# Router placement: running expert counts moved out of the choose step, and the last batch's place, put and count order rearranged on VectorE and TensorE

A Trainium2 kernel in raw Bass, reviewed for correctness before it was run.

## The reference

~~~python
import numpy as np
import jax
import jax.numpy as jnp
def _softmax(x, axis=-1):
    return jax.nn.softmax(x, axis=axis)
def _gelu(x):
    return jax.nn.gelu(x, approximate=True)
def _silu(x):
    return jax.nn.silu(x)
def _sigmoid(x):
    return jax.nn.sigmoid(x)
def _layernorm(x, axis=-1, eps=1e-05):
    m = jnp.mean(x, axis=axis, keepdims=True)
    v = jnp.var(x, axis=axis, keepdims=True)
    return (x - m) / jnp.sqrt(v + eps)
def _scatter_add(tgt, idx, src, axis=0):
    return tgt.at[idx].add(src)
def _segment_sum(src, seg, n):
    return jax.ops.segment_sum(src, seg, n)
kernel_name = 'mk_flamingo_gated_d2_seqx_r4_119c44'
def setup_inputs(seed: int=0):
    np.random.seed(seed)
    _w = jnp.asarray
    def _rec_inputs():
        import jax
        import jax.numpy as jnp
        _rk = jax.random.key(seed)
        x = -0.0003929 + 0.9999 * jax.random.normal(jax.random.fold_in(_rk, 1), (4, 512, 256), jnp.float32)
        _lenS = 512 - jax.random.randint(jax.random.fold_in(_rk, 7), (4,), 0, max(1, 512 // 4) + 1, jnp.int32)
        _lenS2 = 1601 - jax.random.randint(jax.random.fold_in(_rk, 8), (4,), 0, max(1, 1601 // 4) + 1, jnp.int32)
        _ctx_1024P = jax.random.normal(jax.random.fold_in(_rk, 11), (4, 16, 256), jnp.float32)
        _ctx_1024c = jax.random.dirichlet(jax.random.fold_in(_rk, 511), 0.3 * jnp.ones((16,), jnp.float32), (4, 1601))
        _ctx_1024t = jnp.einsum('bsk,bkd->bsd', _ctx_1024c, _ctx_1024P)
        _ctx_1024t = _ctx_1024t * jax.lax.rsqrt(jnp.mean(jnp.square(_ctx_1024t)) + 1e-12) * 0.953939
        ctx_1024 = 4.13588e-05 + 0.999923 * (_ctx_1024t + 0.3 * jax.random.normal(jax.random.fold_in(_rk, 611), (4, 1601, 256), jnp.float32))
        _g = jax.random.normal(jax.random.fold_in(_rk, 9001), (2, 2), jnp.float32)
        _g = jnp.sign(_g) * jnp.maximum(jnp.abs(_g), 1.0) + (_g == 0) * 1.0
        g_xattn = _g[0]
        g_ffn = _g[1]
        return (x, ctx_1024, g_xattn, g_ffn)
    x, ctx_1024, g_xattn, g_ffn = _rec_inputs()
    def _L0_xattn_setup():
        import jax, jax.numpy as jnp
        import numpy as np
        H = 256
        B = 8
        L_CHAR = 512
        L_SUB = 256
        def _linear(x, W, b):
            return jnp.einsum('blh,oh->blo', x, W) + b
        def _interp_linear(x, out_len):
            L_in = x.shape[1]
            pos = (jnp.arange(out_len, dtype=x.dtype) + 0.5) * (L_in / out_len) - 0.5
            pos = jnp.clip(pos, 0.0, L_in - 1)
            lo = jnp.floor(pos).astype(jnp.int32)
            hi = jnp.minimum(lo + 1, L_in - 1)
            w = (pos - lo.astype(x.dtype))[None, :, None]
            return x[:, lo] * (1 - w) + x[:, hi] * w
        key = jax.random.key(seed)
        ks = jax.random.split(key, 18)
        s = 0.02
        inp = {'char_emb': jax.random.normal(ks[0], (B, L_CHAR, H), jnp.float32), 'subword_emb': jax.random.normal(ks[1], (B, L_SUB, H), jnp.float32)}
        names = ['Wq_c', 'Wk_s', 'Wv_s', 'Wq_s', 'Wk_c', 'Wv_c']
        for i, n in enumerate(names):
            inp[n] = jax.random.normal(ks[2 + 2 * i], (H, H), jnp.float32) * s
            inp['b' + n[1:]] = jax.random.normal(ks[3 + 2 * i], (H,), jnp.float32) * s
        inp['Wg'] = jax.random.normal(ks[14], (H, 2 * H), jnp.float32) * s
        inp['bg'] = jax.random.normal(ks[15], (H,), jnp.float32) * s
        return inp
    _L0_xattn_all = _L0_xattn_setup()
    _L0_xattn_in = {k: v for k, v in _L0_xattn_all.items() if k in ('Wq_c', 'bq_c', 'Wk_s', 'bk_s', 'Wv_s', 'bv_s', 'Wq_s', 'bq_s', 'Wk_c', 'bk_c', 'Wv_c', 'bv_c', 'Wg', 'bg')}
    del _L0_xattn_all
    def _L0_ffn_setup():
        import jax, jax.numpy as jnp
        import numpy as np
        B, S, D = (2, 1024, 256)
        H = 1024
        E = 8
        K = 4
        key = jax.random.key(seed)
        kx, kr, ku, kd = jax.random.split(key, 4)
        x = jax.random.normal(kx, (B, S, D), dtype=jnp.float32)
        router_w = jax.random.normal(kr, (D, E), dtype=jnp.float32) / np.sqrt(D)
        up_w = jax.random.normal(ku, (E, D, H), dtype=jnp.float32) / np.sqrt(D)
        down_w = jax.random.normal(kd, (E, H, D), dtype=jnp.float32) / np.sqrt(H)
        return {'x': x, 'router_w': router_w, 'up_w': up_w, 'down_w': down_w}
    _L0_ffn_all = _L0_ffn_setup()
    _L0_ffn_in = {k: v for k, v in _L0_ffn_all.items() if k in ('router_w', 'up_w', 'down_w')}
    del _L0_ffn_all
    def _L1_xattn_setup():
        import jax, jax.numpy as jnp
        import numpy as np
        C = 256
        B, SQ, SKV = (4, 512, 512)
        key = jax.random.key(seed)
        ks = jax.random.split(key, 10)
        s = 1.0 / np.sqrt(C)
        return {'x': jax.random.normal(ks[0], (B, SQ, C), jnp.float32), 'content_embeddings': jax.random.normal(ks[1], (B, SKV, C), jnp.float32), 'Wq': jax.random.normal(ks[2], (C, C), jnp.float32) * s, 'bq': jnp.zeros((C,), jnp.float32), 'Wk': jax.random.normal(ks[3], (C, C), jnp.float32) * s, 'bk': jnp.zeros((C,), jnp.float32), 'Wv': jax.random.normal(ks[4], (C, C), jnp.float32) * s, 'bv': jnp.zeros((C,), jnp.float32), 'Wo': jax.random.normal(ks[5], (C, C), jnp.float32) * s, 'bo': jnp.zeros((C,), jnp.float32)}
    _L1_xattn_all = _L1_xattn_setup()
    _L1_xattn_in = {k: v for k, v in _L1_xattn_all.items() if k in ('Wq', 'bq', 'Wk', 'bk', 'Wv', 'bv', 'Wo', 'bo')}
    del _L1_xattn_all
    def _L1_ffn_setup():
        import jax, jax.numpy as jnp
        import numpy as np
        B, T, D = (2, 512, 256)
        E, K, FF = (8, 2, 1024)
        def _reference_tuple_inner(x, gate_w, gate_b, w1, b1, w2, b2):
            n_experts = w1.shape[0]
            gate_logits = x @ gate_w + gate_b
            topk_vals, topk_idx = jax.lax.top_k(gate_logits, K)
            topk_w = jax.nn.softmax(topk_vals, axis=-1)
            onehot = jax.nn.one_hot(topk_idx, n_experts, dtype=x.dtype)
            comb = jnp.sum(onehot * topk_w[..., None], axis=2)
            h = jax.nn.gelu(jnp.einsum('btd,edf->ebtf', x, w1) + b1[:, None, None, :], approximate=False)
            y = jnp.einsum('ebtf,efd->ebtd', h, w2) + b2[:, None, None, :]
            output = jnp.einsum('ebtd,bte->btd', y, comb)
            expert_counts = jnp.sum(onehot, axis=(0, 1, 2)).astype(jnp.float32)
            return (output, gate_logits, topk_idx, expert_counts)
        key = jax.random.key(seed)
        ks = jax.random.split(key, 4)
        scale = 0.02
        return {'x': jax.random.normal(ks[0], (B, T, D), jnp.float32), 'gate_w': jax.random.normal(ks[1], (D, E), jnp.float32) * scale, 'gate_b': jnp.zeros((E,), jnp.float32), 'w1': jax.random.normal(ks[2], (E, D, FF), jnp.float32) * scale, 'b1': jnp.zeros((E, FF), jnp.float32), 'w2': jax.random.normal(ks[3], (E, FF, D), jnp.float32) * scale, 'b2': jnp.zeros((E, D), jnp.float32)}
    _L1_ffn_all = _L1_ffn_setup()
    _L1_ffn_in = {k: v for k, v in _L1_ffn_all.items() if k in ('gate_w', 'gate_b', 'w1', 'b1', 'w2', 'b2')}
    del _L1_ffn_all
    return {'x': x, 'ctx_1024': ctx_1024, 'g_xattn': g_xattn, 'g_ffn': g_ffn, 'L0_xattn_Wq_c': _L0_xattn_in['Wq_c'], 'L0_xattn_bq_c': _L0_xattn_in['bq_c'], 'L0_xattn_Wk_s': _L0_xattn_in['Wk_s'], 'L0_xattn_bk_s': _L0_xattn_in['bk_s'], 'L0_xattn_Wv_s': _L0_xattn_in['Wv_s'], 'L0_xattn_bv_s': _L0_xattn_in['bv_s'], 'L0_xattn_Wq_s': _L0_xattn_in['Wq_s'], 'L0_xattn_bq_s': _L0_xattn_in['bq_s'], 'L0_xattn_Wk_c': _L0_xattn_in['Wk_c'], 'L0_xattn_bk_c': _L0_xattn_in['bk_c'], 'L0_xattn_Wv_c': _L0_xattn_in['Wv_c'], 'L0_xattn_bv_c': _L0_xattn_in['bv_c'], 'L0_xattn_Wg': _L0_xattn_in['Wg'], 'L0_xattn_bg': _L0_xattn_in['bg'], 'L0_ffn_router_w': _L0_ffn_in['router_w'], 'L0_ffn_up_w': _L0_ffn_in['up_w'], 'L0_ffn_down_w': _L0_ffn_in['down_w'], 'L1_xattn_Wq': _L1_xattn_in['Wq'], 'L1_xattn_bq': _L1_xattn_in['bq'], 'L1_xattn_Wk': _L1_xattn_in['Wk'], 'L1_xattn_bk': _L1_xattn_in['bk'], 'L1_xattn_Wv': _L1_xattn_in['Wv'], 'L1_xattn_bv': _L1_xattn_in['bv'], 'L1_xattn_Wo': _L1_xattn_in['Wo'], 'L1_xattn_bo': _L1_xattn_in['bo'], 'L1_ffn_gate_w': _L1_ffn_in['gate_w'], 'L1_ffn_gate_b': _L1_ffn_in['gate_b'], 'L1_ffn_w1': _L1_ffn_in['w1'], 'L1_ffn_b1': _L1_ffn_in['b1'], 'L1_ffn_w2': _L1_ffn_in['w2'], 'L1_ffn_b2': _L1_ffn_in['b2']}
def reference(x, ctx_1024, g_xattn, g_ffn, L0_xattn_Wq_c, L0_xattn_bq_c, L0_xattn_Wk_s, L0_xattn_bk_s, L0_xattn_Wv_s, L0_xattn_bv_s, L0_xattn_Wq_s, L0_xattn_bq_s, L0_xattn_Wk_c, L0_xattn_bk_c, L0_xattn_Wv_c, L0_xattn_bv_c, L0_xattn_Wg, L0_xattn_bg, L0_ffn_router_w, L0_ffn_up_w, L0_ffn_down_w, L1_xattn_Wq, L1_xattn_bq, L1_xattn_Wk, L1_xattn_bk, L1_xattn_Wv, L1_xattn_bv, L1_xattn_Wo, L1_xattn_bo, L1_ffn_gate_w, L1_ffn_gate_b, L1_ffn_w1, L1_ffn_b1, L1_ffn_w2, L1_ffn_b2):
    import jax
    import jax.numpy as jnp
    def _L0_xattn_ref(char_emb, subword_emb, Wq_c, bq_c, Wk_s, bk_s, Wv_s, bv_s, Wq_s, bq_s, Wk_c, bk_c, Wv_c, bv_c, Wg, bg):
        import jax, jax.numpy as jnp
        import numpy as np
        H = 256
        B = 8
        L_CHAR = 512
        L_SUB = 256
        def _linear(x, W, b):
            return jnp.einsum('blh,oh->blo', x, W) + b
        def _interp_linear(x, out_len):
            L_in = x.shape[1]
            pos = (jnp.arange(out_len, dtype=x.dtype) + 0.5) * (L_in / out_len) - 0.5
            pos = jnp.clip(pos, 0.0, L_in - 1)
            lo = jnp.floor(pos).astype(jnp.int32)
            hi = jnp.minimum(lo + 1, L_in - 1)
            w = (pos - lo.astype(x.dtype))[None, :, None]
            return x[:, lo] * (1 - w) + x[:, hi] * w
        h = char_emb.shape[-1]
        scale = 1.0 / jnp.sqrt(jnp.asarray(h, char_emb.dtype))
        Q_char = _linear(char_emb, Wq_c, bq_c)
        K_sub = _linear(subword_emb, Wk_s, bk_s)
        V_sub = _linear(subword_emb, Wv_s, bv_s)
        scores = jnp.einsum('bqh,bkh->bqk', Q_char, K_sub) * scale
        char2sub = jnp.einsum('bqk,bkh->bqh', jax.nn.softmax(scores, axis=-1), V_sub)
        Q_sub = _linear(subword_emb, Wq_s, bq_s)
        K_char = _linear(char_emb, Wk_c, bk_c)
        V_char = _linear(char_emb, Wv_c, bv_c)
        scores2 = jnp.einsum('bqh,bkh->bqk', Q_sub, K_char) * scale
        sub2char = jnp.einsum('bqk,bkh->bqh', jax.nn.softmax(scores2, axis=-1), V_char)
        L_char = char_emb.shape[1]
        if sub2char.shape[1] != L_char:
            sub2char = _interp_linear(sub2char, L_char)
        gate_in = jnp.concatenate([char2sub, sub2char], axis=-1)
        gate = jax.nn.sigmoid(jnp.einsum('blh,oh->blo', gate_in, Wg) + bg)
        return gate * char2sub + (1 - gate) * sub2char
    def _L0_ffn_ref(x, router_w, up_w, down_w):
        import jax, jax.numpy as jnp
        import numpy as np
        B, S, D = (2, 1024, 256)
        H = 1024
        E = 8
        K = 4
        router_logits = jnp.einsum('bsd,de->bse', x, router_w)
        routing_weights = jax.nn.softmax(router_logits, axis=-1)
        topk_weights, topk_indices = jax.lax.top_k(routing_weights, K)
        topk_weights = topk_weights / jnp.sum(topk_weights, axis=-1, keepdims=True)
        h = jnp.einsum('bsd,edh->bseh', x, up_w)
        h = jax.nn.gelu(h)
        expert_outputs = jnp.einsum('bseh,ehd->bsed', h, down_w)
        gathered = jnp.take_along_axis(expert_outputs, topk_indices[:, :, :, None], axis=2)
        output = jnp.sum(topk_weights[:, :, :, None] * gathered, axis=2)
        return output
    def _L1_xattn_ref(x, content_embeddings, Wq, bq, Wk, bk, Wv, bv, Wo, bo):
        import jax, jax.numpy as jnp
        import numpy as np
        C = 256
        B, SQ, SKV = (4, 512, 512)
        queries = x @ Wq.T + bq
        keys = content_embeddings @ Wk.T + bk
        values = content_embeddings @ Wv.T + bv
        scale = 1.0 / jnp.sqrt(jnp.asarray(C, x.dtype))
        scores = jnp.einsum('bqc,bkc->bqk', queries, keys) * scale
        attn = jax.nn.softmax(scores, axis=-1)
        attended = jnp.einsum('bqk,bkc->bqc', attn, values)
        out = x + attended
        return out @ Wo.T + bo
    def _L1_ffn_ref(x, gate_w, gate_b, w1, b1, w2, b2):
        import jax, jax.numpy as jnp
        import numpy as np
        B, T, D = (2, 512, 256)
        E, K, FF = (8, 2, 1024)
        def _reference_tuple_inner(x, gate_w, gate_b, w1, b1, w2, b2):
            n_experts = w1.shape[0]
            gate_logits = x @ gate_w + gate_b
            topk_vals, topk_idx = jax.lax.top_k(gate_logits, K)
            topk_w = jax.nn.softmax(topk_vals, axis=-1)
            onehot = jax.nn.one_hot(topk_idx, n_experts, dtype=x.dtype)
            comb = jnp.sum(onehot * topk_w[..., None], axis=2)
            h = jax.nn.gelu(jnp.einsum('btd,edf->ebtf', x, w1) + b1[:, None, None, :], approximate=False)
            y = jnp.einsum('ebtf,efd->ebtd', h, w2) + b2[:, None, None, :]
            output = jnp.einsum('ebtd,bte->btd', y, comb)
            expert_counts = jnp.sum(onehot, axis=(0, 1, 2)).astype(jnp.float32)
            return (output, gate_logits, topk_idx, expert_counts)
        return _reference_tuple_inner(x, gate_w, gate_b, w1, b1, w2, b2)[0]
    x = x + jnp.tanh(g_xattn[0]) * _L0_xattn_ref(_layernorm(x, axis=-1), ctx_1024, L0_xattn_Wq_c, L0_xattn_bq_c, L0_xattn_Wk_s, L0_xattn_bk_s, L0_xattn_Wv_s, L0_xattn_bv_s, L0_xattn_Wq_s, L0_xattn_bq_s, L0_xattn_Wk_c, L0_xattn_bk_c, L0_xattn_Wv_c, L0_xattn_bv_c, L0_xattn_Wg, L0_xattn_bg)
    x = x + jnp.tanh(g_ffn[0]) * _L0_ffn_ref(_layernorm(x, axis=-1), L0_ffn_router_w, L0_ffn_up_w, L0_ffn_down_w)
    x = x + jnp.tanh(g_xattn[1]) * _L1_xattn_ref(_layernorm(x, axis=-1), ctx_1024, L1_xattn_Wq, L1_xattn_bq, L1_xattn_Wk, L1_xattn_bk, L1_xattn_Wv, L1_xattn_bv, L1_xattn_Wo, L1_xattn_bo)
    x = x + jnp.tanh(g_ffn[1]) * _L1_ffn_ref(_layernorm(x, axis=-1), L1_ffn_gate_w, L1_ffn_gate_b, L1_ffn_w1, L1_ffn_b1, L1_ffn_w2, L1_ffn_b2)
    return x
_drawn_inputs = setup_inputs
def setup_inputs(seed=0):
    import zlib
    import numpy as np
    out = dict(_drawn_inputs(seed))
    spreads = {'g_ffn': (-1.0, 0.6),
     'L1_xattn_bq': (0.0, 0.58),
     'L1_xattn_bk': (0.0, 0.8),
     'L1_xattn_bv': (0.0, 0.1),
     'L1_xattn_bo': (0.0, 0.1),
     'L1_ffn_gate_b': (0.0, 0.29),
     'L1_ffn_b1': (0.0, 0.574),
     'L1_ffn_b2': (0.0, 0.1)}
    factors = {'L0_xattn_Wq_c': 8.0,
     'L0_xattn_bq_c': 8.0,
     'L0_xattn_Wk_s': 8.0,
     'L0_xattn_bk_s': 8.0,
     'L0_xattn_bv_s': 4.874,
     'L0_xattn_Wq_s': 8.0,
     'L0_xattn_bq_s': 8.0,
     'L0_xattn_Wk_c': 8.0,
     'L0_xattn_bk_c': 8.0,
     'L0_xattn_Wv_c': 6.549,
     'L0_xattn_bv_c': 4.949,
     'L0_xattn_Wg': 8.0,
     'L0_xattn_bg': 8.0}
    for name, (base, spread) in spreads.items():
        noise = np.random.default_rng([zlib.crc32(name.encode()), seed]).standard_normal(out[name].shape)
        drawn = base * np.exp(spread * noise) if base else spread * noise
        out[name] = jnp.asarray(drawn.astype(out[name].dtype))
    for name, factor in factors.items():
        out[name] = (out[name] * factor).astype(out[name].dtype)
    return out
~~~

## The kernel before

This version passed the check below.

Parts that the change does not touch are left out, as marked.

~~~python
from contextlib import ExitStack
import numpy as np
import concourse.bass as bass
from concourse import mybir
F32 = mybir.dt.float32
F16 = mybir.dt.float16
I32 = mybir.dt.int32
F32R = mybir.dt.float32r
ALU = mybir.AluOpType
ACT = mybir.ActivationFunctionType
AX = mybir.AxisListType
P = 128
BATCH, TOK, D = 4, 512, 256
CTX = 1601
KD = D // P
TT = TOK // P
NT = BATCH * TT
CHUNKS = 4
CW = 2 * -(-CTX // (2 * CHUNKS))
CTXP = CHUNKS * CW
CLAST = CTX - (CHUNKS - 1) * CW
CT = -(-CTX // P)
CREM = CTX - (CT - 1) * P
E, H = 8, 1024
HT = H // P
TOP = (4, 2)
EPS = 1e-5
SCALE = 1.0 / float(np.sqrt(np.float32(D)))
BLOCK = 256
BT = BLOCK // P
NB = BATCH * TOK // BLOCK
M = NB * BT
ROWS = BLOCK + BATCH * TOK
ROW = D + E
STAGE = 1024
HP = HT // 2
ACTS = 3
HOLD = (12884, 196)
EARLY = (3, 2)
ENDS = ((7, 6, 1, 2, 3, 5, 4), (7, 6, 5, 4, 1, 3, 2))
_COLS = [
# ... lines 42 to 46 left out
COL = {}
# ... lines 48 to 51 left out
NCOL = _at
PAIRED = COL["bk_s"][0], COL["router1"][1]
# ... lines 54 to 117 left out
def build(nc, t, out):
    ctx = ExitStack()
    with ctx:
        signals = []
        def signal(name):
            signals.append(Signal(ctx.enter_context(nc.semaphore(name))))
            return signals[-1]
        def sb(name, shape, dtype=F32, stack=ctx):
            return stack.enter_context(nc.sbuf_tensor(name, shape, dtype))
# ... lines 127 to 129 left out
        ps = ctx.enter_context(nc.psum_tensor("banks", [P, 8, 512], F32))
# ... lines 131 to 167 left out
        chosen = sb("chosen", [P, NT, E], F16)
        earlier = sb("earlier", [P, BATCH + 1, E], F16)
        lists = sb("lists", [P, E * M])
        tables = sb("onehot", [P, 2 * E * P], F16)
        shared = [tables[:, i * E * P:(i + 1) * E * P] for i in range(2)]
# ... lines 173 to 204 left out
        WQ, WK, WQS, WKC, WVC, WVS, WG = range(7)
        WV, WO = 2, 3
# ... lines 207 to 306 left out
        rows_d = [nc.dram_tensor(f"rows{i}", (ROWS, ROW), F32, kind="Internal").ap() for i in range(2)]
        acc_d = [nc.dram_tensor("residual0", (ROWS, D), F32, kind="Internal").ap(), out]
# ... lines 309 to 1126 left out
            rows = turned_into("r", layer, b)
            a = COL[f"router{layer}"][0] - PAIRED[0]
            for i in range(TT):
                for k in range(KD):
                    for part in rows:
                        mm = q.e.matmul(bank[:, 2 * E * i:2 * E * (i + 1)], part[:, k, i * P:(i + 1) * P],
                                        small_p[:, a + k * E:a + (k + 1) * E, :].rearrange("p e h -> p (e h)"),
                                        start=i == 0 and k == 0 and part is rows[0], stop=k == KD - 1, skip_group_check=True)
            mm.then_inc(*route_pe.mark(use))
        def before_this(layer, b):
            return (layer, b - 1) if b else (layer - 1, BATCH - 1)
        def scalar_choose(q, layer, b):
            q.wait_ge(*route_dve.of("shifted", layer, b))
            q.e.activation(logits[:, :, :], logits[:, :, :], ACT.Exp).then_inc(*route_act.mark(("exp", layer, b)))
        def chosen_of(b):
            return chosen[:, b * TT:(b + 1) * TT, :]
        def vector_choose(q, layer, b):
            use = ("choose", layer, b)
            lg = gen.of(use)[:, 0:TT * E * 2].rearrange("p (t e h) -> p t e h", t=TT, e=E)
            every = logits[:, :, :]
            q.wait_ge(*route_pe.of(*use))
            q.wait_ge(*route_pe.of("put", *before_this(layer, b), TT - 1))
            q.wait_ge(*route_dve.last())
            q.e.tensor_reduce(every, lg, AX.X, ALU.add).then_inc(*route_dve.mark(use))
            if layer:
                gb = col("gate_b").unsqueeze(1).to_broadcast([P, TT, E])
                q.wait_ge(*route_dve.last())
                q.e.tensor_tensor(every, every, gb, ALU.add).then_inc(*route_dve.mark())
            other = every.unsqueeze(2).to_broadcast([P, TT, E, E])
            own = every.unsqueeze(3).to_broadcast([P, TT, E, E])
            low_ = col("lower").rearrange("p (a b) -> p a b", a=E).unsqueeze(1).to_broadcast([P, TT, E, E])
            q.wait_ge(*route_dve.last())
            q.e.tensor_reduce(peak[:, :], every, AX.X, ALU.max).then_inc(*route_dve.mark())
            q.e.tensor_tensor(above, other, own, ALU.is_gt).then_inc(*route_dve.mark())
            q.e.tensor_tensor(same, other, own, ALU.is_equal).then_inc(*route_dve.mark())
            q.wait_ge(*route_dve.last())
            q.e.tensor_tensor(every, every, peak[:, :].unsqueeze(2).to_broadcast([P, TT, E]), ALU.subtract).then_inc(
                *route_dve.mark(("shifted", layer, b)))
            q.e.tensor_tensor(same, same, low_, ALU.mult).then_inc(*route_dve.mark())
            q.wait_ge(*route_dve.last())
            q.e.tensor_tensor(above, above, same, ALU.add).then_inc(*route_dve.mark())
            q.wait_ge(*route_dve.last())
            q.e.tensor_reduce(rank[:, :, :], above, AX.X, ALU.add).then_inc(*route_dve.mark())
            q.wait_ge(*route_dve.last())
            if b == 0:
                q.e.memset(earlier[:, 0, :], 0.0).then_inc(*route_dve.mark())
            q.e.tensor_scalar(chosen_of(b), rank[:, :, :], float(TOP[layer]), None, ALU.is_lt).then_inc(
                *route_dve.mark(("chosen", layer, b)))
            for i in range(TT):
                was, now = (earlier[:, b + (i > 0), :], earlier[:, b + 1, :])
                q.wait_ge(*route_dve.last())
                q.e.tensor_tensor(now, was, chosen[:, b * TT + i, :], ALU.add).then_inc(*route_dve.mark(("earlier", layer, b)))
        def vector_weigh(q, layer, b):
            every = logits[:, :, :]
            q.wait_ge(*route_act.of("exp", layer, b))
            q.wait_ge(*route_dve.last())
            q.e.tensor_tensor(every, every, chosen_of(b), ALU.mult).then_inc(*route_dve.mark())
            q.wait_ge(*route_dve.last())
            q.e.tensor_reduce(total[:, :], every, AX.X, ALU.add).then_inc(*route_dve.mark())
            q.wait_ge(*route_dve.last())
            q.e.reciprocal(total[:, :], total[:, :]).then_inc(*route_dve.mark())
            q.wait_ge(*route_dve.last())
            q.e.scalar_tensor_tensor(xn[:, :, D:ROW], every, tanh_g[:, 2 + layer:3 + layer],
                                     total[:, :].unsqueeze(2).to_broadcast([P, TT, E]), ALU.mult, ALU.mult).then_inc(
                *route_dve.mark(("weights", layer, b)))
        def sync_rows(q, layer, b):
            q.wait_ge(*applied.of("out", layer, b))
            q.wait_ge(*route_dve.of("weights", layer, b))
            dst = of_batch(rows_d[layer], b).rearrange("(t p) d -> p t d", p=P)
            q.e.dma_start(dst, xn).then_inc(*rows_out[layer].mark((layer, b), 16))
        def sync_residual(q, layer, b):
            q.wait_ge(*x_out.of(layer, b, "all"))
            dst = of_batch(acc_d[layer], b).rearrange("(t p) d -> p t d", p=P)
            q.e.dma_start(dst, x_tile(layer, b)[:, :, :]).then_inc(*residual_out[layer].mark((layer, b), 16))
        def tensor_place(q, layer, b):
            use = ("place", layer, b)
            bank, emptied = gen.take(use, route_dve, use)
            q.wait_ge(*emptied)
            if b == BATCH - 1:
                stay_busy(q, bank, 16)
            q.wait_ge(*half_in.of("half"))
            q.wait_ge(*route_dve.of("chosen", layer, b))
            q.e.matmul(bank[:, 0:TT * E], before, chosen_of(b).rearrange("p t e -> p (t e)"), start=True, stop=False,
                       skip_group_check=True)
            for i in range(TT):
                count = earlier[:, b, :] if i == 0 else chosen[:, b * TT + i - 1, :]
                mm = q.e.matmul(bank[:, i * E:TT * E].rearrange("p (t e) -> p t e", e=E), ones,
                                count.unsqueeze(1).to_broadcast([P, TT - i, E]), start=False, stop=i == TT - 1,
                                skip_group_check=True)
            if b == EARLY[layer] - 1:
                q.wait_ge(*route_dve.of("earlier", layer, b))
                mm = q.e.matmul(bank[:, TT * E:TT * E + E], ones, earlier[:, b + 1, :], start=False, stop=True,
                                skip_group_check=True)
            mm.then_inc(*route_pe.mark(use))
        def vector_skip(q, layer, b):
            taken = gen.of(("place", layer, b))[:, TT * E:TT * E + 1]
            q.wait_ge(*route_dve.last())
            q.e.tensor_scalar(skip_f[:, :], taken, col("token")[:, 0:1], -1.0, ALU.add, ALU.mult).then_inc(*route_dve.mark())
            q.wait_ge(*route_dve.last())
            q.e.tensor_scalar(skip_i[:, :], skip_f[:, :], float(BLOCK + P), None, ALU.add).then_inc(*route_dve.mark())
            q.wait_ge(*route_dve.last())
            q.e.tensor_scalar(skip_i[:, :], skip_i[:, :], P.bit_length() - 1, None, ALU.arith_shift_right).then_inc(*route_dve.mark())
            q.wait_ge(*route_dve.last())
            q.e.tensor_scalar(skip_h[:, :], skip_i[:, :], 0.0, None, ALU.max).then_inc(*route_dve.mark())
            q.wait_ge(*route_dve.last())
            sofar = earlier[:, b + 1, 0:1]
            q.e.tensor_tensor(sofar, sofar, skip_h[:, :], ALU.add).then_inc(*route_dve.mark(("place", layer, b)))
        def vector_early_list(q, layer):
            part = lists[:, 0:BT]
            q.wait_ge(*scored.of(layer, BATCH - 1, TT - 1))
            q.e.tensor_scalar(exp[layer].i_last[1], col("spare"), BLOCK - 1.0, None, ALU.add).then_inc(*handed.mark(("last", layer, -2)))
            q.wait_ge(*route_dve.last())
            q.e.scalar_tensor_tensor(spare_early[:, :], part, 0.0, col("spare"), ALU.is_equal, ALU.mult).then_inc(*route_dve.mark())
            q.wait_ge(*route_dve.last())
            q.e.scalar_tensor_tensor(list_i[:, 0:BT], part, BLOCK - 1.0, spare_early[:, :], ALU.add, ALU.add).then_inc(
                *route_dve.mark(("early", layer)))
        def vector_place(q, layer, b):
            vector_place_number(q, layer, b)
            vector_place_parts(q, layer, b)
        def vector_place_number(q, layer, b):
            use = ("place", layer, b)
            q.wait_ge(*route_pe.of(*use))
            q.e.scalar_tensor_tensor(place[:, :], gen.of(use)[:, 0:TT * E], 1.0, chosen_of(b).rearrange("p t e -> p (t e)"),
                                     ALU.add, ALU.mult).then_inc(*route_dve.mark(use))
        def vector_place_parts(q, layer, b):
            q.wait_ge(*route_dve.of("place", layer, b))
            q.e.tensor_scalar(place_i[:, :], place[:, :], -1.0, None, ALU.add).then_inc(*route_dve.mark())
# ... lines 1254 to 1266 left out
            if b == EARLY[layer] - 1:
                vector_skip(q, layer, b)
        def vector_mark(q, layer, b, i):
            q.wait_ge(*(route_pe.of("put", layer, b, i - 2) if i >= 2 else route_dve.last()))
            q.wait_ge(*route_dve.of("part", layer, b))
# ... lines 1272 to 1277 left out
        def tensor_put(q, layer, b, i):
            first = i - i % together(b)
            use = ("lists", layer, b, first)
            if i == first:
                bank, emptied = gen.take(use, route_dve, use)
# ... lines 1283 to 1293 left out
        def vector_put(q, layer, b, i):
            use = ("lists", layer, b, i)
            placed = gen.of(use)[:, 0:E * M]
            q.wait_ge(*route_pe.of("put", layer, b, i + together(b) - 1))
            q.wait_ge(*route_dve.last())
            if b == 0 and i == 0:
                q.e.tensor_copy(lists[:, :], placed).then_inc(*route_dve.mark(use))
            else:
                q.e.tensor_tensor(lists[:, :], lists[:, :], placed, ALU.add).then_inc(*route_dve.mark(use))
        def tensor_count(q, layer):
            use = ("count", layer)
            bank, emptied = gen.take(use, route_dve, use)
            q.wait_ge(*emptied)
            q.wait_ge(*route_dve.of("earlier", layer, BATCH - 1))
            q.e.matmul(bank[:, 0:E], ones, earlier[:, BATCH, :], start=True, stop=True, skip_group_check=True).then_inc(
                *route_pe.mark(use))
        def vector_count(q, layer):
# ... lines 1311 to 1314 left out
        def vector_finish_lists(q, layer):
            q.wait_ge(*route_dve.last())
            spare = col("spare").unsqueeze(1).to_broadcast([P, E * NB - 1, BT])
            others, filled = lists[:, BT:], place3[:, BT:]
            q.e.scalar_tensor_tensor(filled.rearrange("p (a t) -> p a t", t=BT), others.rearrange("p (a t) -> p a t", t=BT),
                                     0.0, spare, ALU.is_equal, ALU.mult).then_inc(*route_dve.mark())
# ... lines 1321 to 1503 left out
        def vector_attention_0(q):
            pieces = context(0, 0)
            vector_zeros(q)
            vector_start(q)
            vector_measure(q, "in", 0, 0)
            convert(q, "d", [("w", 0, 0)])
            convert(q, "d", pieces[0:3])
            vector_fold(q, 0)
            vector_turn_x(q, "xl", 0, 0)
            convert(q, "d", [pieces[3], ("w", 0, 1), pieces[4]])
            vector_queries(q, 0, 0)
            vector_bias(q, 0, 0)
            convert(q, "d", pieces[5:8])
            for b in range(BATCH):
                more = b + 1 < BATCH
                for i in range(TT + 2):
                    if 1 <= i <= TT:
                        vector_turn_probs(q, 0, b, i - 1)
                    if i < TT:
                        vector_scores(q, 0, b, i)
                    if i >= 2:
                        vector_turn_mix(q, 0, b, i - 2)
                    if i == 0:
                        if b:
                            vector_turn_out(q, b - 1)
                            vector_back_keys(q, b)
                            vector_back_row(q, b)
                            vector_measure(q, "out", 0, b - 1)
                            convert(q, "d", context(0, b)[6:8])
                        else:
                            vector_fold_back(q)
                    elif i == 1:
                        if b == 0:
                            vector_back_keys(q, b)
                            vector_back_row(q, b)
                            convert(q, "d", [("w", 0, 2)])
                            vector_second_biases(q)
                        picks_free(q, b, 0)
                        convert(q, "d", [("pick", b, 0)])
                    elif i == 2:
                        if b:
                            vector_turn_x(q, "r", 0, b - 1)
                        if more:
                            vector_measure(q, "in", 0, b + 1)
                    elif i == 3:
                        if b:
                            vector_choose(q, 0, b - 1)
                    elif i == 4:
                        if b:
                            vector_weigh(q, 0, b - 1)
                            vector_place(q, 0, b - 1)
                        vector_back_scores(q, b, 0, 0)
                        vector_back_scores(q, b, 0, 1)
                        if b:
                            vector_mark(q, 0, b - 1, 0)
                    elif i == 5:
                        vector_back_scores(q, b, 0, 2)
                        if b:
                            vector_mark(q, 0, b - 1, 1)
                        vector_back_scores(q, b, 0, 3)
                        picks_free(q, b, 1)
                        convert(q, "d", [("pick", b, 1)])
                        vector_back_sums(q, b, 0, 0, TT)
                    if 1 <= i <= TT:
                        vector_mix(q, 0, b, i - 1)
                pieces = context(0, b + 1) if more else []
                if more:
                    vector_turn_x(q, "xl", 0, b + 1)
                if b:
                    vector_put(q, 0, b - 1, 0)
                convert(q, "d", pieces[0:1])
                for i in range(TT):
                    vector_back_scores(q, b, 1, i)
                    if i == 1:
                        vector_back_sums(q, b, 1, 0, 2)
                        convert(q, "d", pieces[1:2])
                vector_back_sums(q, b, 1, 2, 2)
                for i in range(TT):
                    vector_back_finish(q, b, i)
                if more:
                    vector_queries(q, 0, b + 1)
                convert(q, "d", pieces[2:3])
                if b:
                    vector_mark(q, 0, b - 1, 2)
                    vector_mark(q, 0, b - 1, 3)
                convert(q, "d", pieces[3:4])
                if not more:
                    convert(q, "d", [quarter(0, 0, 0), quarter(0, 0, 1)])
                if b:
                    vector_put(q, 0, b - 1, 2)
                if not more:
                    vector_early_list(q, 0)
# ... lines 1596 to 1644 left out
        LAST = BATCH * TT
# ... lines 1646 to 1738 left out
                    if more:
                        scalar_queries(q, 1, b + 1)
                elif i == 3 and more:
                    q.wait_ge(*scored.of(1, b, TT - 1))
                    convert(q, "a", columns_of(b + 1))
                if 1 <= t <= LAST:
                    scalar_mix(q, 1, *of_tile(t - 1))
                if i == 0:
                    for piece in rows_of(b)[0:2] if b else []:
                        q.wait_ge(*mixed_up.of(1, b - 1, TT - 1, piece[3]))
                        convert(q, "a", [piece])
        def vector_attention_1(q):
            vector_measure(q, "in", 1, 0)
            vector_fold(q, 1)
            vector_turn_x(q, "xl", 1, 0)
            vector_queries(q, 1, 0)
            vector_bias(q, 1, 0)
            vector_wide(q)
            vector_measure(q, "in", 1, 1)
            for t in range(LAST + 2):
                b, i = of_tile(t)
                more = b + 1 < BATCH
                if 1 <= t <= LAST:
                    vector_turn_probs(q, 1, *of_tile(t - 1))
                if 2 <= b < BATCH and i == 3:
                    vector_mark(q, 1, b - 2, 0)
                    vector_mark(q, 1, b - 2, 1)
                mix_first = b >= 2 and i < 2
                if mix_first:
                    vector_turn_mix(q, 1, *of_tile(t - 2))
                if t < LAST:
                    vector_scores(q, 1, b, i)
                if t >= 2 and not mix_first:
                    vector_turn_mix(q, 1, *of_tile(t - 2))
                if t == 0:
                    vector_fold_output(q)
                if i == 0:
                    if b >= 3:
                        vector_put(q, 1, b - 3, 2)
                    if b == BATCH:
                        vector_early_list(q, 1)
                        convert(q, "d", [quarter(1, 0, 0), quarter(1, 0, 1)])
                    if b >= 2:
                        vector_choose(q, 1, b - 2)
                elif i == 1:
                    convert(q, "d", rows_of(b) if b else [])
                    if b == BATCH:
                        vector_turn_block(q, 1, 0, 0)
                        vector_place_parts(q, 1, b - 2)
                        vector_mark(q, 1, b - 2, 0)
                        vector_mark(q, 1, b - 2, 1)
                        convert(q, "d", [quarter(1, 0, 2)])
                    elif b >= 2:
                        vector_weigh(q, 1, b - 2)
                        vector_place(q, 1, b - 2)
                    if b:
                        vector_output(q, b - 1)
                        vector_measure(q, "out", 1, b - 1)
                    if b == BATCH:
                        vector_put(q, 1, b - 2, 0)
                        vector_mark(q, 1, b - 2, 2)
                        vector_mark(q, 1, b - 2, 3)
                        vector_low(q, 1, 0, 0, 0)
                        vector_low(q, 1, 0, 0, 1)
                        convert(q, "d", [quarter(1, 0, 3)])
                    if more:
                        vector_turn_x(q, "xl", 1, b + 1)
                elif i == 2:
                    if b:
                        vector_turn_x(q, "r", 1, b - 1)
                    if b + 2 < BATCH:
                        vector_measure(q, "in", 1, b + 2)
                    if more:
                        vector_queries(q, 1, b + 1)
                elif i == 3:
                    if more:
                        vector_bias(q, 1, b + 1)
                    if b >= 2:
                        vector_put(q, 1, b - 2, 0)
                    convert(q, "d", columns_of(b + 1))
                    if b >= 2:
                        vector_mark(q, 1, b - 2, 2)
                        vector_mark(q, 1, b - 2, 3)
                if 1 <= t <= LAST:
                    vector_mix(q, 1, *of_tile(t - 1))
                if t == LAST:
                    vector_weigh(q, 1, b - 2)
                    vector_place_number(q, 1, b - 2)
        def gpsimd_attention_1(q):
# ... lines 1828 to 1954 left out
                    tensor_turn_block(q, layer, e, j + 1)
                if h == 2 and j == always(e) and e + 1 < E:
                    tensor_turn_block(q, layer, e + 1, 0)
        def tensor_block(q, layer, e, j):
            n = numbered(e, j)
            if j and n > 1:
                for f in range(HT):
                    tensor_down(q, layer, n - 1, e, f)
            tensor_ups(q, layer, e, j, range(HP))
        def tensor_end(q, layer, e, j, before_):
            up, turned, down = [s.count - c for s, c in zip((up_done, turned_block, down_done), before_)]
            for f in range(HT):
                tensor_down(q, layer, numbered(e, j) - 1, e, f, (up, turned, down - HP))
        def tensor_expert(q, layer, e):
            own, at = [up_done, turned_block, down_done], {}
            held = count_of(q, layer, e)
            for j in range(always(e), NB):
                if j + 1 < NB:
                    told = q.far_branch(held, BLOCK * (j + 1))
                tensor_block(q, layer, e, j)
                if j + 1 < NB:
                    at[j + 1] = [s.count for s in own], dict(q.passed)
                    q.e.br_cmp(q.e.to_reg(held), BLOCK * (j + 1), on_true=f"end_{layer}_{e}_{j + 1}",
                               on_false=f"block_{layer}_{e}_{j + 1}", comp_op="IS_LE").branch_hint(told)
                    q.go_on_at(f"block_{layer}_{e}_{j + 1}")
            for f in range(HT):
                tensor_down(q, layer, numbered(e, NB - 1), e, f)
            q.e.br(f"after_{layer}_{e}")
            for j in ENDS[layer]:
                if j in at:
                    q.go_on_at(f"end_{layer}_{e}_{j}")
                    before_, q.passed = at[j][0], dict(at[j][1])
                    tensor_end(q, layer, e, j, before_)
                    q.e.br(f"after_{layer}_{e}")
            q.passed = dict(at[always(e) + 1][1])
            q.go_on_at(f"after_{layer}_{e}")
        def tensor_experts(q, layer):
            b = BATCH - 1
            if layer:
                tensor_put(q, 1, b - 1, 2)
                tensor_put(q, 1, b - 1, 3)
            tensor_turn_x(q, "r", layer, b)
            tensor_find(q, layer, b)
            tensor_place(q, layer, b)
            tensor_count(q, layer)
            for i in range(TT):
                tensor_put(q, layer, b, i)
            for f in range(HT):
                if f == HT - 1:
                    tensor_turn_block(q, layer, 0, 1)
                tensor_down(q, layer, 0, 0, f)
            for e in range(E):
                tensor_expert(q, layer, e)
        gelu = (ACT.Gelu_apprx_tanh, ACT.Gelu)
        def earlier_use(n, h, uses):
            return divmod(n * HP + h - uses, HP)
        def scalar_turn_block(q, layer, e, j):
            n = numbered(e, j)
            q.wait_ge(*turned_block.of(layer, n))
            q.wait_ge(*up_done.of(layer, in_columns(e, j), HP - 1))
            q.e.activation(block_xt(layer, e, j)[0], x_bank(j).rearrange("p (k t) -> p k t", k=KD), ACT.Copy).then_inc(
                *block_hi.mark((layer, n)))
        def scalar_y(q, layer, n, w):
            m = exp[layer]
            q.wait_ge(*down_done.of(layer, n, HP - 1))
            q.wait_ge(*handed.of("w", layer, n))
            q.wait_ge(*added.of(layer, n - 1))
            for i in range(BT):
                q.e.activation(m.y[:, i, :], y_bank[:, i * D:(i + 1) * D], ACT.Copy, scale=w[:, i:i + 1]).then_inc(
                    *y_out.mark((layer, n)))
        def scalar_pair(q, layer, e, j, h):
            m, n = exp[layer], numbered(e, j)
            a = m.act[(n * HP + h) % ACTS]
            q.wait_ge(*up_done.of(layer, n, h))
            q.wait_ge(*hidden_lo.of(layer, *earlier_use(n, h, ACTS)))
            src = up_ring.of((layer, n, h))
            if layer == 0:
                q.e.activation(a, src, gelu[0]).then_inc(*activated.mark((layer, n, h)))
            else:
                for f in range(2):
                    c = slice(f * BLOCK, (f + 1) * BLOCK)
                    q.e.activation(a[:, c], src[:, c], gelu[1], bias=col("b1", e * HT + 2 * h + f)).then_inc(
                        *activated.mark((layer, n, h)))
            q.wait_ge(*activated.last())
            q.wait_ge(*down_done.of(layer, n - 1, h))
            q.e.activation(m.hidden[h][0], a, ACT.Copy).then_inc(*hidden_hi.mark((layer, n, h)))
        def scalar_block(q, layer, e, j):
            m, n = exp[layer], numbered(e, j)
            if j == 0 and e + 1 < E:
                q.wait_ge(*up_done.of(layer, n - 1, HP - 1))
                convert(q, "a", [quarter(layer, e + 1, x) for x in range(KD)])
            scalar_y(q, layer, n - 1, weights_of_before(m, e, j))
# ... lines 2047 to 2084 left out
        def vector_low(q, layer, e, j, h):
            m, n = exp[layer], numbered(e, j)
            hi, lo = m.hidden[h]
            q.wait_ge(*hidden_hi.of(layer, n, h))
            q.e.tensor_tensor(lo, m.act[(n * HP + h) % ACTS], f32(hi), ALU.subtract).then_inc(*hidden_lo.mark((layer, n, h)))
        def vector_block(q, layer, e, j):
            m, n = exp[layer], numbered(e, j)
            more = j == 0 and e + 1 < E
            if more:
                convert(q, "d", [quarter(layer, e + 1, x) for x in range(KD)])
            if j == 0:
                convert(q, "d", ahead(layer, e - 1))
            for h in range(HP):
                vector_low(q, layer, e, j, h)
                if h == (1 if j else 0) and j + 1 < NB:
                    vector_turn_block(q, layer, e, j + 1)
                if h == 1:
                    vector_keep_last(q, layer, e, j)
                if h == 2 and j == always(e) and e + 1 < E:
                    vector_turn_block(q, layer, e + 1, 0)
                if more and h != 1:
                    q.wait_ge(*down_done.of(layer, n - 1, HP - 1))
                if more and h == 0:
                    high_part(q, quarter(layer, e + 1, KD))
                elif more and h == 2:
                    low_part(q, quarter(layer, e + 1, KD))
                elif more and h == 3:
                    convert(q, "d", [quarter(layer, e + 1, KD + 1)])
        def vector_own(q):
            q.wait_ge(*mixed_up.of(1, BATCH - 1, TT - 1, 3))
            q.e.tensor_copy(exp[1].own, col("own")[0:2 * E, :].unsqueeze(2).to_broadcast([2 * E, E, P])).then_inc(
                *set_up.mark("own"))
        def vector_experts(q, layer):
            b, own = BATCH - 1, [block_lo, hidden_lo, handed]
            if layer:
                vector_own(q)
                vector_put(q, 1, b - 1, 2)
            vector_turn_x(q, "r", layer, b)
            vector_low(q, layer, 0, 0, 2)
            vector_low(q, layer, 0, 0, 3)
            vector_choose(q, layer, b)
            vector_weigh(q, layer, b)
            vector_place(q, layer, b)
            vector_mark(q, layer, b, 0)
            vector_count(q, layer)
            for i in range(1, TT):
                vector_mark(q, layer, b, i)
            vector_put(q, layer, b, 0)
            vector_finish_lists(q, layer)
            q.wait_ge(*rows_out[layer].of(layer, b))
            q.wait_ge(*residual_out[layer].of(layer, b))
            convert(q, "d", [quarter(layer, 1, x) for x in range(KD)])
            vector_turn_block(q, layer, 0, 1)
            vector_keep_last(q, layer, 0, 0)
            convert(q, "d", [quarter(layer, 1, x) for x in range(KD, 4)])
            for e in range(E):
                if e:
                    vector_block(q, layer, e, 0)
                blocks(q, layer, own, e, vector_block)
        others_begun, adds_begun = [0, 0], [0]
        def gpsimd_gather(q, layer, e, j):
            g, there = block_rows(layer, e, j), other_in[j % 2] if j > 1 else second_in if j else first_in
            q.wait_ge(*turned_block.of(layer, in_place(e, j)))
            q.wait_ge(*handed.of("w", layer, in_place(e, j)))
            if j in (2, 3) and (layer or e):
                q.e.wait_ge(there.sem, q.e.snap(others_begun[j % 2]))
                q.e.nop().then_inc(*rested.mark())
            known = BLOCK + EARLY[layer] * TOK if (e, j) == (0, 0) else ROWS
            for i in range(BT):
                o = e * M + j * BT + i
                q.e.indirect_dma_start(out=g[:, i, :], out_offset=None, in_=rows_d[layer][0:known, :],
                                       in_offset=bass.IndirectOffsetOnAxis(ap=list_i[:, o:o + 1], axis=0)).then_inc(
                    *there.mark((layer, e, j), 16))
            if j > 1:
                q.e.reg_add(others_begun[j % 2], others_begun[j % 2], 16 * BT)
        def gpsimd_there(q, layer, e, j):
            q.e.wait_ge(other_in[j % 2].sem, q.e.snap(others_begun[j % 2]))
            q.e.nop().then_inc(*other_there.mark((layer, e, j)))
        def gpsimd_add(q, layer, e, j):
            m, n = exp[layer], numbered(e, j)
            q.wait_ge(*y_out.of(layer, n - 1))
            if j == 0:
                q.wait_ge(*handed.of("last", layer, n - 1))
            for i in range(BT):
                o = e * M + (j - 1) * BT + i
                at = list_i[:, o:o + 1] if j else m.i_last[(e - 1) % 2][:, i:i + 1]
                q.e.indirect_dma_start(out=acc_d[layer], out_offset=bass.IndirectOffsetOnAxis(ap=at, axis=0),
                                       in_=m.y[:, i, :], in_offset=None, compute_op=ALU.add).then_inc(*adding.mark(None, 16))
            q.e.reg_add(adds_begun[0], adds_begun[0], 16 * BT)
        def gpsimd_added(q, layer, n):
# ... lines 2175 to 2324 left out
def kernel(**inputs):
# ... lines 2326 to 2372 left out
    a["half"] = np.concatenate([np.triu(np.ones((P, P)), 1), np.ones((P, P)), np.tile(np.arange(P), (P, 1)),
                                np.tile(np.arange(M), (P, 1))], axis=1).astype(np.float16)
    nc = _bacc.Bacc("TRN2", target_bir_lowering=False, num_devices=1)
    arrays, handles = {}, {}
    for name, v in a.items():
        v = np.ascontiguousarray(v)
        arrays[f"in_{name}"] = v
        handles[name] = nc.dram_tensor(f"in_{name}", v.shape, mybir.dt.from_np(v.dtype), kind="ExternalInput").ap()
    out = nc.dram_tensor("out_x", (ROWS, D), F32, kind="ExternalOutput").ap()
# ... lines 2382 to 2385 left out
~~~

## The change

For the last batch of each layer, the path from the routing choice to the slot lists is critical. The four chained adds that build `earlier` are not needed for that batch's own placement, so they move from `vector_choose` into `vector_earlier`. In the expert phase `vector_earlier` runs after the first one-hot table has been handed over. TensorE then issues the first list matmul before the expert count, and it waits for the lists to be read out of PSUM before it starts the down projections.

~~~diff
--- before.py
+++ after.py
@@ -1167,12 +1167,13 @@
             q.e.tensor_tensor(above, above, same, ALU.add).then_inc(*route_dve.mark())
             q.wait_ge(*route_dve.last())
             q.e.tensor_reduce(rank[:, :, :], above, AX.X, ALU.add).then_inc(*route_dve.mark())
             q.wait_ge(*route_dve.last())
-            if b == 0:
-                q.e.memset(earlier[:, 0, :], 0.0).then_inc(*route_dve.mark())
             q.e.tensor_scalar(chosen_of(b), rank[:, :, :], float(TOP[layer]), None, ALU.is_lt).then_inc(
                 *route_dve.mark(("chosen", layer, b)))
+        def vector_earlier(q, layer, b):
+            if b == 0:
+                q.e.memset(earlier[:, 0, :], 0.0).then_inc(*route_dve.mark(("earlier", layer, -1)))
             for i in range(TT):
                 was, now = (earlier[:, b + (i > 0), :], earlier[:, b + 1, :])
                 q.wait_ge(*route_dve.last())
                 q.e.tensor_tensor(now, was, chosen[:, b * TT + i, :], ALU.add).then_inc(*route_dve.mark(("earlier", layer, b)))
@@ -1205,8 +1206,9 @@
             if b == BATCH - 1:
                 stay_busy(q, bank, 16)
             q.wait_ge(*half_in.of("half"))
             q.wait_ge(*route_dve.of("chosen", layer, b))
+            q.wait_ge(*route_dve.of("earlier", layer, b - 1))
             q.e.matmul(bank[:, 0:TT * E], before, chosen_of(b).rearrange("p t e -> p (t e)"), start=True, stop=False,
                        skip_group_check=True)
             for i in range(TT):
                 count = earlier[:, b, :] if i == 0 else chosen[:, b * TT + i - 1, :]
@@ -1547,8 +1549,9 @@
                             vector_measure(q, "in", 0, b + 1)
                     elif i == 3:
                         if b:
                             vector_choose(q, 0, b - 1)
+                            vector_earlier(q, 0, b - 1)
                     elif i == 4:
                         if b:
                             vector_weigh(q, 0, b - 1)
                             vector_place(q, 0, b - 1)
@@ -1779,8 +1782,9 @@
                         vector_early_list(q, 1)
                         convert(q, "d", [quarter(1, 0, 0), quarter(1, 0, 1)])
                     if b >= 2:
                         vector_choose(q, 1, b - 2)
+                        vector_earlier(q, 1, b - 2)
                 elif i == 1:
                     convert(q, "d", rows_of(b) if b else [])
                     if b == BATCH:
                         vector_turn_block(q, 1, 0, 0)
@@ -1995,11 +1999,13 @@
                 tensor_put(q, 1, b - 1, 3)
             tensor_turn_x(q, "r", layer, b)
             tensor_find(q, layer, b)
             tensor_place(q, layer, b)
-            tensor_count(q, layer)
             for i in range(TT):
                 tensor_put(q, layer, b, i)
+                if i == 0:
+                    tensor_count(q, layer)
+            q.wait_ge(*route_dve.of("lists", layer, b, 0))
             for f in range(HT):
                 if f == HT - 1:
                     tensor_turn_block(q, layer, 0, 1)
                 tensor_down(q, layer, 0, 0, f)
@@ -2125,10 +2131,12 @@
             vector_choose(q, layer, b)
             vector_weigh(q, layer, b)
             vector_place(q, layer, b)
             vector_mark(q, layer, b, 0)
+            vector_earlier(q, layer, b)
+            vector_mark(q, layer, b, 1)
             vector_count(q, layer)
-            for i in range(1, TT):
+            for i in range(2, TT):
                 vector_mark(q, layer, b, i)
             vector_put(q, layer, b, 0)
             vector_finish_lists(q, layer)
             q.wait_ge(*rows_out[layer].of(layer, b))
~~~

## The check

The check is the build for the chip, then a run in the instruction-level simulator with its race detector on. The run must end, and the outputs must be finite and agree with the reference within bounds. The ways it can end:

A. it passes
B. a data race: two accesses to the same memory (SBUF, PSUM or DRAM) that nothing orders, a PSUM bank conflict among them
C. a semaphore race: a wait that different increments can meet, or an increment or clear that is not ordered with a wait and can change what the wait sees
D. deadlock or hang: instructions wait on each other for ever, whether the build finds the cycle, the simulator stops, or the run times out
E. NaN or inf turns up in an output or on the way
F. wrong values: finite, but they differ from the reference by more than the check allows
G. a read of memory that was never written or still holds another tile's data, or an access out of bounds
H. the build refuses the kernel: no space, an operand or instruction that the hardware rules do not allow, or a check of the builder such as low-precision accumulation
I. the chip stops the program with an error

## The review, before the run

**`earlier`, row 0.** The memset used to precede the `chosen` mark, so waiting for `chosen` covered it. It now follows that mark. `tensor_place` reads `earlier[:, 0, :]` for b = 0, and the new `q.wait_ge(*route_dve.of("earlier", layer, b - 1))` names key `("earlier", layer, -1)`. The memset marks exactly that key in each layer. Its count is one above `chosen`, so an earlier satisfied wait cannot swallow it.

**`earlier`, rows 1 to 4.** Row b is written by `vector_earlier(b-1)`, which VectorE runs before `chosen(b)` in every phase. Layer 0 calls choose then earlier for batches 0, 1, 2 at `i == 3`. Layer 1 calls them at `i == 0` for b-2 = 0, 1, 2. Batch 3 is in `vector_experts`. All eight pairs are present.

**In-place skip.** `vector_skip` rewrites `earlier[:, b + 1, 0:1]` after the `earlier` mark, for b = 2 in layer 0 and b = 1 in layer 1. The next reader on TensorE, `tensor_place(b+1)`, also waits for `chosen(b+1)`, which is later on the same counter. The early-batch matmul that reads row b+1 still has its own wait. Batch 3 never skips, so running `vector_place` before `vector_earlier` there changes nothing.

**VectorE hazards.** Each add in `vector_earlier` follows `q.wait_ge(*route_dve.last())`. `vector_weigh` also waits on `last()`, which now covers `chosen`. `vector_mark(1)` waits on `last()` too, now the final `earlier` add. The memset has no wait directly before it. It shares no bytes with the `chosen` operation, and older accesses to row 0 are already ordered.

**Deadlock in the expert phase.**
- TensorE runs place, put 0, count, puts 1 to 3, then the lists wait.
- VectorE runs choose, weigh, place, mark 0, earlier, mark 1, count, marks 2 and 3, put.
- Put 0 needs mark 0, and count needs earlier(3), which does not wait for count.
- Put 1 needs mark 1, issued before VectorE waits for count.
- Mark 2 needs put 0 and mark 3 needs put 1.
- `vector_put` needs put 3, already issued when TensorE reaches the lists wait.

No cycle follows from these edges. The puts already depended on the Exp result, so the lists wait adds no dependence on ScalarE.

**PSUM banks; the least trusted place.** `tensor_count` now takes a `gen` bank while the lists group is still open across four puts. For the last batch `vector_experts` calls `vector_put` only for index 0, so all four puts share one bank. If `gen` had one bank, count would wait for `lists` to be emptied, which waits for put 3, which sits behind count. That would hang.

The ring size is not shown. The added `route_dve.of("lists", layer, b, 0)` wait points to at least two banks, one of them reused by the down or turn stage. Formerly count would sit in the reused bank, and passing put 1 implied it had been read. With the order swapped, lists would sit there, so a wait becomes necessary. That wait also covers count, because `vector_count` precedes `vector_put` on VectorE. With two banks, lists would replace choose and count would replace place, both already read.

With a different bank, count's `start=True` cannot clear the lists group's written bits; the Trainium skill's PSUM page limits that clearing to one bank. The later puts look up their bank by key, so an intervening take should not move them.

**Ring position afterwards.** Each layer still makes the same number of takes; only two neighbours are exchanged. Later `gen` users obtain the previous holder's wait from `take`.

**Other checks.** The one-hot tables alternate as before, guarded by the put waits. Counts include batch 3 because `tensor_count` still waits for `("earlier", layer, BATCH - 1)`. Shapes, dtypes and arithmetic do not change, so numerics match the passing version.

Chances: A 86%, B 4%, C 1%, D 5%, E 0.5%, F 1.5%, G 1%, H 0.5%, I 0.5%.

Forecast: A.

## The result

The version passed the check. It also gave the right result on a Trainium2 chip.

## An earlier try

An earlier version of this change failed with a data race:

~~~text
PsumBankConflict: PSUM bank conflict (core 0): DVE READ(banks) and the earlier PE WRITE(banks) both use PSUM bank 6, partitions 0-31, and nothing orders them: the earlier instruction is PE instruction #2470 and engine DVE is only synchronized with PE instructions through #2452. Two engines may not access one 2048-byte PSUM bank within the same 32-partition quadrant at the same time, reads included and whether or not their bytes overlap (here partitions 0-127 on PE and 0-127 on DVE): the bank is one single-ported RAM per partition and the hardware does not arbitrate. On trn2 the NEFF runs to completion and NRT reports TRAINIUM_NC_ERROR_TYPE_PSUM_COLLISION (NRT_EXEC_COMPLETED_WITH_ERR, code 1004), a colliding read can return corrupted data and a colliding Activation or DVE write is mostly dropped; measured for every pairing of a PE write, an Activation read or write and a DVE read or write in one block, clean across quadrants and across banks. Order the two with a semaphore wait, or put them on different banks. (neuron-cc's scheduler fences such pairs, in a pass concourse does not run; Tile serializes the accesses to each PSUM bank.)
[cut]
~~~

From that version to this one:

~~~diff
--- before.py
+++ after.py
@@ -1998,18 +1998,19 @@
                 tensor_put(q, 1, b - 1, 2)
                 tensor_put(q, 1, b - 1, 3)
             tensor_turn_x(q, "r", layer, b)
             tensor_find(q, layer, b)
             tensor_place(q, layer, b)
             for i in range(TT):
                 tensor_put(q, layer, b, i)
                 if i == 0:
                     tensor_count(q, layer)
+            q.wait_ge(*route_dve.of("lists", layer, b, 0))
             for f in range(HT):
                 if f == HT - 1:
                     tensor_turn_block(q, layer, 0, 1)
                 tensor_down(q, layer, 0, 0, f)
             for e in range(E):
                 tensor_expert(q, layer, e)
         gelu = (ACT.Gelu_apprx_tanh, ACT.Gelu)
         def earlier_use(n, h, uses):
             return divmod(n * HP + h - uses, HP)
~~~

## Which parts matter

Each of these was run through the same check:

- the change without its part at lines 1209 to 1209 (from `q.e.matmul(bank[:, 0:TT * E], before, chosen_of(b).rearrange("p t e ->`) of the kernel before: passed the check
- the change without its part at lines 1999 to 2002 (from `tensor_count(q, layer)`) of the kernel before: passed the check

## Why

**The swap of count and put 0 on TensorE.** This is the riskiest place, and the runs decide most of it. The earlier try had the same order, put 0 and then `tensor_count(q, layer)`. It lacked `q.wait_ge(*route_dve.of("lists", layer, b, 0))` before the down projections. It failed with a conflict on PSUM bank 6: a VectorE read was not ordered with PE instruction #2470, and VectorE was synchronized with PE only through #2452. Adding the wait is the whole printed difference to the passing version.

The wait works because VectorE runs `vector_count` before `vector_put(q, layer, b, 0)`, whose operation carries the `lists` mark. Once TensorE has passed the wait, both reads out of PSUM are done. The `tensor_down` and `tensor_turn_block` calls that follow may then write either of those banks without meeting these two reads.

**Why the old order needed no such wait.** The run without the part at lines 1999 to 2002 restores count before all puts and drops the lists wait. VectorE keeps its new order, and the run passed. So the need for the wait comes from the TensorE swap, not from moving the `earlier` adds.

The likely mechanism is the two exchanged takes from `gen`. In the old order count holds the bank that is soon written again, and mark 2, which a later put consumes, follows `vector_count` on VectorE. In the new order the lists hold that bank, and without the added wait nothing between put 3 and the first later write says that they have been read. The message names neither the function of #2470 nor the holder of bank 6, so this mechanism is inferred.

**No hang.** In TensorE's code put 3 stands before the lists wait, and `vector_put` waits, apart from `route_dve.last()`, for put 3 (taking `together(b)` as 4 for the last batch). Count waits for `("earlier", layer, BATCH - 1)`; VectorE marks that in `vector_earlier`, before `vector_count`. Mark 2 waits for put 0, and put 0 stands before count on TensorE. Two slips would close a cycle, both not run:
- the lists wait placed inside the loop ahead of put 3;
- `vector_earlier` placed after `vector_count`, if that function waits for the count matmul.

**Rows of `earlier`.** `vector_earlier` follows `vector_choose` for every batch, with other work between the two only in the expert phase. Row b is written before `chosen(b)` on the same engine. Row 0 is now zeroed after the `chosen` mark, and the key `("earlier", layer, -1)` with the new wait in `tensor_place` orders it. Yet the run without that wait (line 1209) passed. Some other wait may already cover the memset, possibly in TensorE's attention code, which is left out. The runs do not show which. Under this check the wait is not needed; it states the dependency directly.

**The chain on VectorE.** Each add in `vector_earlier` waits for `route_dve.last()`, and `vector_weigh` waits for `last()` before it reads `chosen_of(b)`. Batch 3 never reaches `vector_skip`, since `EARLY = (3, 2)`, so placing before summing is harmless there.

**Numbers.** The adds, their operands and their order within the chain are unchanged. Count still waits until batch 3 is included.

## On a chip

The version also gave the right result on a Trainium2 chip. A right result cannot by itself rule out a bank collision that depends on timing; the Trainium skill's PSUM page says that near the edge of the overlap a colliding read can be wrong even without an error, so the ordering argument rests on the waits in the code and the race detector.

## The review in hindsight

The forecast was right. The deciding step was "With the order swapped, lists would sit there, so a wait becomes necessary." The earlier try confirms that the wait is necessary, and the run with the old TensorE order confirms that the swap made it so. The remark that the wait also covers count, because `vector_count` precedes `vector_put`, holds from the printed code.

Two limits remain. The review gave its least trusted place mainly a hang as the way to fail; the failure actually met there was a bank conflict, letter B. The review also explained row 0 of `earlier` only through the new wait in `tensor_place`. The run without that wait passed, so the account is valid but does not show that the wait is needed.

## What to carry to other kernels

When two users of a rotating set of PSUM banks swap places, work out again which bank the next phase writes and which read of it is still unfinished. An order that earlier waits happened to give can vanish with the swap, even if no wait was removed. Place the new wait ahead of the first such write, and after the last instruction that the awaited engine needs in order to reach its mark. A wait whose removal still passes may be redundant, so do not take its presence as proof that it carries the ordering, and do not remove it until the wait that does carry it has been found.
